# A change to a kernel

A Trainium2 kernel in raw Bass. Each change is traced through the code before it is run; then its result is given, and at the end why.

## The inputs

From the reference program:

~~~python
kernel_name = 'mk_macaron_d2_jaxref_r8_5f0de3'
~~~

The reference program's inputs, by name, type and shape:

~~~text
L0_attn_tokens: float32 [4, 512, 128]
L0_attn_norm_w: float32 [128]
L0_attn_Wq: float32 [128, 1024]
L0_attn_Wkv: float32 [128, 2048]
L0_attn_Wout: float32 [1024, 128]
L0_attn_Wg: float32 [128, 16]
L0_ffn_W1: float32 [512, 128]
L0_ffn_b1: float32 [512]
L0_ffn_W2: float32 [128, 512]
L0_ffn_b2: float32 [128]
L1_attn_ln_gamma: float32 [128]
L1_attn_ln_beta: float32 [128]
L1_attn_w_qkv: float32 [3072, 128]
L1_attn_w_out: float32 [128, 1024]
L1_attn_b_out: float32 [128]
L1_ffn_Wg: float32 [128, 8]
L1_ffn_bg: float32 [8]
L1_ffn_W1: float32 [8, 128, 512]
L1_ffn_W2: float32 [8, 512, 128]
L1_ffn_W3: float32 [8, 128, 512]
~~~

## The kernel

This version passes the check below. Parts that the changes do not touch are left out, as marked.

~~~python
import math
from contextlib import ExitStack
import concourse.bass as bass
from concourse import mybir
from concourse.bass import ds
F32 = mybir.dt.float32
F16 = mybir.dt.float16
BF16 = mybir.dt.bfloat16
I32 = mybir.dt.int32
U32 = mybir.dt.uint32
ALU = mybir.AluOpType
ACT = mybir.ActivationFunctionType
AX = mybir.AxisListType
PHASES = ("ffn", "attn0", "ffn", "moe", "attn1", "moe")
def macaron_block(nc: bass.Bass, ins, out, phases):
    tokens = ins["L0_attn_tokens"]
    NB, SEQ, D = tokens.shape
    P = 128
    TOK = NB * SEQ
    NT = TOK // P
    TPB = SEQ // P
    CH = 512
    NCH = TOK // CH
    TPC = CH // P
    INNER = ins["L0_attn_Wq"].shape[1]
    HEADS = ins["L0_attn_Wg"].shape[1]
    DH = INNER // HEADS
    PAIRS = HEADS // 2
    ITEMS = NB * PAIRS
    DFF = ins["L0_ffn_W1"].shape[0]
    FB = DFF // P
    EXPERTS, _, H = ins["L1_ffn_W1"].shape
# ... lines 33 to 35 left out
    HNT = NT // PARTS
    HCH = NCH // PARTS
    HT = (TOPK * TOK // PARTS + EXPERTS * (P - 1)) // P
# ... lines 39 to 43 left out
    EXP_LIFT = 4.0
# ... lines 45 to 47 left out
    with ctx:
        def sb(name, shape, dt):
            return ctx.enter_context(nc.sbuf_tensor(name, shape, dt))
        def sem(name):
            return ctx.enter_context(nc.semaphore(name))
# ... lines 53 to 58 left out
        identh = sb("identh", [P, P], F16)
        mask_qk = sb("mask_qk", [P, CH], F32)
        tri = sb("tri", [P, 3, P], F16)
        lift = sb("lift", [P, 1], F32)
        ones32 = sb("ones32", [P, P], F32)
        onesh = sb("onesh", [P, P], F16)
        sel = sb("sel", [P, P], F16)
        before = sb("before", [P, P], F16)
# ... lines 67 to 119 left out
        def carve(shape, dt):
            size = math.prod(shape)
            words = size if dt in (F32, I32, U32) else size // 2
            at = used[0]
            used[0] += words
            assert used[0] <= ARENA, used[0]
            v = arena[:, at:at + words]
            if dt != F32:
                v = v.bitcast(dt)
            names = "abcdef"[:len(shape)]
            if len(shape) > 1:
                v = v.rearrange(f"p ({' '.join(names)}) -> p {' '.join(names)}",
                                **{c: s for c, s in zip(names, shape)})
            return v
# ... lines 134 to 144 left out
        VH = carve([RING, TPB, 2, DH + 2], F16)
        VL = carve([RING, TPB, 2, DH], F16)
        PCOLS = 1280
        walk_at = used[0]
        P32 = carve([2, PCOLS], F32)
# ... lines 150 to 162 stand in the diff
        BIG = 60000.0
        used[0] = 18224
# ... lines 165 to 204 left out
        ps = ctx.enter_context(nc.psum_tensor("ps", [P, 8, CH], F32))
# ... lines 206 to 237 left out
        s_pool_step = sem("pool_step")
# ... lines 239 to 275 left out
        s_v_hi = sem("v_hi")
        s_v_lo = sem("v_lo")
# ... lines 278 to 287 stand in the diff
        s_ph_pool = sem("ph_pool")
        s_ph_last = sem("ph_last")
# ... lines 290 to 335 left out
            def step(ins):
                n[0] += 1
                ins.then_inc(chain, 1)
                eng.wait_ge(chain, n[0])
# ... lines 340 to 413 left out
        def hidden(f, c, k):
            u = NCH * FB * f + FB * c + k
            if f == 0:
                return u, HH_0[:, c % 2, k, :], HL_0[:, c % 2, k, :]
# ... lines 418 to 424 stand in the diff
        def seq_of(j):
            return j // PAIRS
        def run_items(body, turns):
            for t in turns:
# ... lines 429 to 433 left out
        KEY_AT = {k: UNIT_AT[u] + at for u, unit in enumerate(EXP_UNITS) for k, at in unit}
        TLAGS = (0, 1, 2, 3)
        OUT_LAG = 8
        def run_tiles(m, stages, carried):
            for t in range(ETILES + TLAGS[-1]):
                for f, lag in zip(stages, TLAGS):
                    if f is not None and 0 <= t - lag < ETILES:
# ... lines 441 to 452 left out
        def _(sp):
# ... lines 454 to 459 left out
            sp.dma_start(f_in[:, 0], ins["L0_ffn_W1"].rearrange("(c p) d -> p c d", p=P)).then_inc(s_f_in, 16)
            sp.dma_start(f_in[:, 1], ins["L0_ffn_W2"].rearrange("p (c f) -> p c f", c=FB)).then_inc(s_f_in, 16)
            x_in = tokens.rearrange("b (t p) d -> p (b t) d", p=P)
            for c in range(1, NCH):
                sp.dma_start(X[:, TPC * c:TPC * (c + 1), :], x_in[:, TPC * c:TPC * (c + 1), :]).then_inc(s_x_in[c], 16)
            for dst, src in small:
                sp.dma_start(dst, src, allow_slow_non_contiguous=True).then_inc(s_small_in, 16)
            for i, (src, dst, _, _, _) in enumerate(heads):
                sp.dma_start(dst, src).then_inc(s_wa_in[i], 16)
            sp.dma_start(wg_in[:, 0:HEADS], ins["L0_attn_Wg"]).then_inc(s_wa_in[4], 16)
            sp.dma_start(wg_in[:, HEADS:HEADS + EXPERTS], ins["L1_ffn_Wg"]).then_inc(s_wa_in[4], 16)
            def expert_block(i):
                src = experts[i][0]
                if i == 0:
                    sp.wait_ge(s_wa_lo, 2)
                elif i == 1:
                    sp.wait_ge(s_lo_pool, 2)
                else:
                    sp.wait_ge(s_lo_pool, 2 + 4 * (i - 1))
# ... lines 479 to 482 left out
                sp.dma_start(dst, src).then_inc(s_e_in[i % 2], 16)
            def second_layer():
                sp.wait_ge(s_lo_pool, 2 + 4 * len(experts))
                flat = stage[:].rearrange("p a b -> p (a b)")
                sp.dma_start(flat[:, 0:3 * INNER].rearrange("p (c d) -> p c d", d=D), wqkv1).then_inc(s_w1_in, 16)
                sp.dma_start(flat[:, 3 * INNER:4 * INNER], wout1).then_inc(s_w1_in, 16)
            def rows_out(n, c):
                sp.wait_ge(s_ln_xn, NORM_NO[n, c])
                at = c % HCH * CH
                sp.dma_start(x_rows[c // HCH][at:at + CH].rearrange("(p t) d -> p t d", t=TPC),
                             XN[:, TPC * c:TPC * (c + 1), :]).then_inc(s_x_rows[c // HCH], 16)
            def results_in(m, h):
                for k in range(YRING):
                    sp.wait_ge(s_y_out[k], moved(m, k, HT * (h + 1)))
                for c in range(HCH * h, HCH * (h + 1)):
                    for j in range(TOPK):
                        at = j * TOK + c * CH
                        sp.dma_start(Yt[:, c, j], y_rows[at:at + CH].rearrange("(p t) d -> p t d", t=TPC)
                                     ).then_inc(s_y_got[c], 16)
# ... lines 502 to 507 stand in the diff
                        sp.wait_ge(s_o_lo, j + 1)
                        if j >= 1:
                            sp.wait_ge(s_op_ps, j)
                        sp.dma_start_transpose(OT.rearrange("p k i d -> p (k i) d"), OS.rearrange("p k c -> p (k c)")
                                               ).then_inc(s_o_turned, 16)
                    if a == 0 and t == 0:
                        expert_block(0)
                    if a == 0 and t == 1:
                        expert_block(1)
                    if a == 0 and t in (6, 10, 14, 18):
                        expert_block((t - 6) // 4 + 2)
                    if a == 0 and t == 27:
                        second_layer()
                    if t in ROWS_OUT[a]:
                        rows_out(*ROWS_OUT[a][t])
                run_items(body, range(TURNS))
            ROWS_OUT = ({21: (3, 0), 29: (3, 1)}, {14: (5, 0), 22: (5, 1), 30: (5, 2)})
            def end_loads():
                for k in range(YRING):
                    sp.wait_ge(s_y_out[k], moved(1, k, ETILES))
                for j in range(TOPK):
                    at = j * TOK + HCH * CH
                    sp.dma_start(Yt[:, HCH, j], y_rows[at:at + CH].rearrange("(p t) d -> p t d", t=TPC)
                                 ).then_inc(s_y_end[0][j], 16)
                sp.wait_ge(s_x_moe, TOPK * (NCH + HCH + 1))
                sp.dma_start(x_out[:, TPC * HCH:TPC * (HCH + 1), :], X[:, TPC * HCH:TPC * (HCH + 1), :]
                             ).then_inc(s_out_done, 16)
            x_out = out.rearrange("b (t p) d -> p (b t) d", p=P)
            def stored(h):
                for c in range(HCH * h, HCH * (h + 1)):
                    sp.wait_ge(s_x_moe, TOPK * (NCH + c + 1))
                    sp.dma_start(x_out[:, TPC * c:TPC * (c + 1), :], X[:, TPC * c:TPC * (c + 1), :]
# ... lines 540 to 550 left out
            sp.wait_ge(s_out_done, 16 * (NCH - 1))
            sp.wait_ge(s_act_done, 16)
        @block.gpsimd
        def _(pool):
# ... lines 555 to 560 left out
            g.tensor_copy(identh[:], ident[:]).then_inc(s_const_pool, 1)
# ... lines 562 to 566 left out
            def rstd_of(n, c):
# ... lines 568 to 572 left out
                if twice is None:
# ... lines 574 to 597 left out
            def attention_set():
                g.memset(MX, 0.0)
# ... lines 600 to 614 stand in the diff
                    ins_ = g.affine_select(out=tri_2[:, j], in_=tri_2[:, j], pattern=[[1, P]], compare_op=ALU.is_ge,
# ... lines 616 to 631 stand in the diff
                step(g.memset(onesh[:], 1.0))
                g.affine_select(out=before[:], in_=onesh[:], pattern=[[1, P]], compare_op=ALU.is_gt, fill=0.0,
                                base=0, channel_multiplier=-1)
                g.iota(iota_e[:], pattern=[[0, HNT], [1, EXPERTS]], base=0, channel_multiplier=0,
                       allow_small_or_imprecise_dtypes=True)
                g.iota(T32[:, 0:P], pattern=[[1, P]], base=0, channel_multiplier=0, allow_small_or_imprecise_dtypes=True)
                g.iota(T32[:, P:P + HNT], pattern=[[CH, HCH], [1, TPC]], base=1, channel_multiplier=TPC,
                       allow_small_or_imprecise_dtypes=True)
                for h in range(PARTS):
                    g.iota(pad_row[:, HT * h:HT * (h + 1)], pattern=[[P, HT]],
# ... lines 642 to 647 left out
                step(g.affine_select(out=upto[:], in_=upto[:], pattern=[[1, EXPERTS], [-1, EXPERTS]],
# ... lines 649 to 661 left out
            def attention(a, turns=range(TURNS)):
                def body(t):
                    p, m, s, v, o, z = items(t)
                    if s is not None:
                        j = ITEMS * a + s
                        b = s & 1
                        for u in range(3 if s < ITEMS - 1 else 2):
                            cols = slice(UNIT_AT[u], UNIT_AT[u] + UNIT_W[u])
                            if u == 0:
                                pool.wait_ge(s_ph_act, j + 1)
                            elif s == ITEMS - 1:
                                pool.wait_ge(s_ph_last, 2 * a + 1)
                            else:
                                pool.wait_ge(s_ex_p, 3 * j + u + 1)
                                g.tensor_copy(PH[:, b, :, cols], P32[:, :, cols]).then_inc(s_ph_pool, 1)
                                pool.wait_ge(s_ph_pool, 2 * (j - a) + u)
                            g.tensor_tensor(PL[:, b, :, cols], P32[:, :, cols], PH[:, b, :, cols], ALU.subtract
                                            ).then_inc(s_pl, 1)
                    if a == 0 and t == 0:
                        step_rows()
                    if a == 0 and t == 0:
                        score_steps()
                        head_low(3)
                        routing_tables()
                    if a == 1 and t == 0:
                        x_added(1, 0)
                        x_added(1, 1)
                    if a == 1 and 2 <= t < 6:
                        x_added(1 + t // 2, t % 2)
                    if a == 0:
                        for q in quarters(t):
                            quarter_low(q)
                    if t - 2 in STATS[a]:
                        n, c = STATS[a][t - 2]
                        if n == 2:
                            base_add(n, c, b2h[:])
                        if n == 4:
                            base_add(n, c, bout[:])
                    if t in STATS[a]:
                        rstd_of(*STATS[a][t])
                run_items(body, turns)
# ... lines 703 to 745 left out
        def _(act):
            a_ = nc.scalar
            a_.dma_start(X[:, 0:TPC, :], tokens.rearrange("b (t p) d -> p (b t) d", p=P)[:, 0:TPC, :]).then_inc(s_x_in[0], 16)
            for r in (0, 32):
                a_.dma_start(T32[r:r + 1], ins["L0_ffn_b1"].rearrange("(a n) -> a n", a=1)).then_inc(s_b1_in, 16)
# ... lines 751 to 767 left out
            def hidden_high(f, c, k):
# ... lines 769 to 774 left out
                a_.activation(hi, ps[:, up_bank(f, c, k), :], ACT.Relu).then_inc(s_h_hi, 1)
# ... lines 776 to 779 left out
            def gate_exp(c):
                act.wait_ge(s_g_ps, c + 1)
                a_.activation(gates[:, TPC * c:TPC * (c + 1), :].rearrange("p a b -> p (a b)"),
                              ps[:, gate_bank(c), 0:TPC * HEADS], ACT.Exp, scale=-1.0 / W_UP).then_inc(s_g_exp, 1)
            def head_high(i):
# ... lines 785 to 789 left out
                else:
                    a_.activation(src, src, ACT.Copy, scale=up).then_inc(s_e_up, 1)
            def quarter_high(q):
# ... lines 793 to 795 left out
                a_.activation(src, src, ACT.Copy, scale=W_UP).then_inc(s_e_up, 1)
# ... lines 797 to 827 left out
            a_.activation(WGh[:], wg_in[:, 0:HEADS], ACT.Copy, scale=W_UP).then_inc(s_wa_hi, 1)
            a_.activation(RGh[:], wg_in[:, HEADS:HEADS + EXPERTS], ACT.Copy, scale=W_UP).then_inc(s_wa_hi, 1)
            def chosen_exp(m, h):
                w = PARTS * m + h
                act.wait_ge(s_r_exp, 2 * w + 1)
                a_.activation(wts[:, 1, :], wts[:, 0, :], ACT.Tanh, scale=0.5).then_inc(s_r_exp, 1)
            def attention(a, turns=range(TURNS)):
                base = a * ITEMS
                act.wait_ge(s_att_set, 1)
                def body(t):
                    p, m, s, v, o, z = items(t)
                    def exps(u):
                        j = base + s
                        act.wait_ge(s_st_ps, 3 * j + u + 1)
                        if s >= 1:
                            act.wait_ge(s_pl, 3 * (j - 1) - a + u + 1)
                        a_.activation(P32[:, :, UNIT_AT[u]:UNIT_AT[u] + UNIT_W[u]], ps[:, 4:6, 0:UNIT_W[u]], ACT.Exp,
                                      bias=lift[:]).then_inc(s_ex_p, 1)
                    def p_high():
# ... lines 847 to 850 left out
                        a_.activation(PH[:, s & 1, :, 0:CH], P32[:, :, 0:CH], ACT.Copy).then_inc(s_ph_act, 1)
                    def p_high_last(u):
# ... lines 853 to 855 left out
                        a_.activation(PH[:, s & 1, :, cols], P32[:, :, cols], ACT.Copy).then_inc(s_ph_last, 1)
                    def q_high():
                        j = base + p
                        act.wait_ge(s_q_ps, j + 1)
                        if p >= RING:
                            act.wait_ge(s_st_ps, 3 * (j - RING) + 3)
                        a_.activation(QKh[:, p % RING, 0], ps[:, qv_bank(a, p), :], ACT.Copy, scale=1.0 / W_UP).then_inc(s_q_hi, 1)
                    def k_high():
                        j = base + p
                        act.wait_ge(s_k_ps, j + 1)
                        a_.activation(QKh[:, p % RING, 1], ps[:, k_bank(a, p), :], ACT.Copy, scale=1.0 / W_UP).then_inc(s_k_hi, 1)
                    def output_high():
# ... lines 868 to 871 left out
                        a_.activation(OS[:, 0], O32.rearrange("p a x d -> p (a x d)"), ACT.Copy).then_inc(s_o_hi, 1)
                    def v_high():
                        j = base + p
                        act.wait_ge(s_v_ps, j + 1)
                        if p >= RING:
                            act.wait_ge(s_av_ps, j - RING + 1)
# ... lines 878 to 889 stand in the diff
                        exps(0)
                    if last:
                        p_high()
                    if p is not None:
                        q_high()
                        k_high()
                    if o is not None:
                        output_high()
                    if s is not None:
# ... lines 899 to 903 left out
                    if p is not None:
# ... lines 905 to 910 left out
                        gate_exp(c)
                    if s is not None:
# ... lines 913 to 920 stand in the diff
                        head_high(3)
                    if a == 0:
                        for q in quarters(t):
                            quarter_high(q)
                    if t == ITEMS + 1:
                        chosen_exp(a, 0)
                run_items(body, turns)
# ... lines 928 to 961 left out
            def second_high(i):
                act.wait_ge(s_w_tp, i + 1)
                hi, lo, src, up = second_weights(i)
                a_.activation(hi, src, ACT.Copy, scale=up).then_inc(s_w_hi, 1)
            def moe(m):
                a_.activation(fsm[:, 1, 0:1], fsm[:, 0, 0:1], ACT.Silu)
                def token_high(t, w):
# ... lines 969 to 971 left out
                    a_.activation(XTt[:, t % 2, 0], ps[:, 0, 0:P], ACT.Copy).then_inc(s_t_hi, 1)
                def gate(t, w):
# ... lines 974 to 978 left out
                    a_.activation(SA[:, t % 2, :], ps[:, 1, :], ACT.Silu, scale=wup[:, t:t + 1]).then_inc(s_a_sb, 1)
# ... lines 980 to 985 left out
                def result(t, w):
# ... lines 987 to 990 left out
                    a_.activation(YS[:, k, :], ps[:, 5, 0:D], ACT.Copy, scale=0.5 / W_UP).then_inc(s_y_sb, 1)
# ... lines 992 to 999 left out
            for j in range(TOPK):
                at = j * TOK + 3 * CH
# ... lines 1002 to 1008 left out
        def _(dve):
# ... lines 1010 to 1114 left out
            def x_moe(m, c):
                xs = X[:, TPC * c:TPC * (c + 1), :]
                dve.wait_ge(s_y_got[c], 16 * TOPK * (m + 1))
                for j in range(TOPK):
                    if j == 0:
                        dve.wait_ge(s_x_half, NCH * m + c + 1)
# ... lines 1121 to 1127 stand in the diff
                def body(t):
                    p, m, s, v, o, z = items(t)
# ... lines 1130 to 1147 stand in the diff
                        v_.scalar_tensor_tensor(QKl[:, r, 0], ps[:, qv_bank(a, p), :], 1.0 / W_UP, QKh[:, r, 0], ALU.mult,
                                                ALU.subtract).then_inc(s_q_lo, 1)
# ... lines 1150 to 1163 left out
                    def v_low():
                        r = p % RING
                        dve.wait_ge(s_v_hi, base + p + 1)
                        v_.scalar_tensor_tensor(VL[:, r].rearrange("p a b c -> p (a b) c"),
                                                ps[:, qv_bank(a, p), :].rearrange("p (a c) -> p a c", a=2 * TPB),
                                                1.0 / W_UP,
                                                VH[:, r].rearrange("p a b c -> p (a b) c")[:, :, 0:DH],
                                                ALU.mult, ALU.subtract
                                                ).then_inc(s_v_lo, 1)
                    def evacuate(x):
                        j = base + v
                        n_ = fb + (4 if a == 0 else 2) * v + (2 if a == 0 else 1) * x
                        dve.wait_ge(s_av_ps if x == 1 else s_av0_ps, j + 1)
                        o3 = ps[:, OUT_BANK[x], 0:TPB * (DH + 1)].rearrange("p (a b) -> p a b", a=TPB)
                        den = o3[:, :, DH]
                        if a == 0:
                            q = seq_of(v) * TPB
                            h = (v % PAIRS) * 2 + x
                            dve.wait_ge(s_g_one, seq_of(v) + 1)
                            v_.tensor_tensor(osc[:, 0, x], den, gates[:, q:q + TPB, h], ALU.mult).then_inc(s_o_f, 1)
                            n_ += 1
                            dve.wait_ge(s_o_f, n_)
                            den = osc[:, 0, x]
                        v_.reciprocal(osc[:, 1, x], den).then_inc(s_o_f, 1)
                        dve.wait_ge(s_o_f, n_ + 1)
                        if v >= 1:
                            dve.wait_ge(s_o_lo, j)
                        ins_ = v_.tensor_tensor(O32[:, :, x], o3[:, :, 0:DH],
                                                osc[:, 1, x].unsqueeze(2).broadcast_to([P, TPB, DH]), ALU.mult)
                        if x == 1:
                            ins_.then_inc(s_o_ev, 1)
                    def add_out():
# ... lines 1196 to 1198 left out
                            dve.wait_ge(s_x_based, 2 * NCH + q + 1)
                        xs = X[:, q * TPB:(q + 1) * TPB, :]
# ... lines 1201 to 1213 stand in the diff
                    if t == ITEMS + 1:
                        counts_half(a, 0)
                    if o is not None:
                        output_low()
                    if z is not None and z % PAIRS == PAIRS - 1:
# ... lines 1219 to 1226 stand in the diff
                        hidden_low(1, n, c)
                    if kind == "down":
# ... lines 1229 to 1231 left out
                    if kind == "route":
                        route(n, c)
# ... lines 1234 to 1240 stand in the diff
                        places_half(a, 0, 0)
                        tiles_half(a, 0)
                    if v is not None:
                        evacuate(0)
                        evacuate(1)
                    if s == ITEMS - 1:
                        p_low_last()
# ... lines 1248 to 1253 stand in the diff
                        stats(*STATS[a][t])
                    if t == ITEMS + 1:
                        spread_half(a, 0)
                    if t == ITEMS + 2:
                        weights_half(a, 0)
                    if t == ITEMS + 3:
                        homes_half(a, 0)
                    if t == TURNS - 1:
                        stats(2 + 3 * a, 3)
                run_items(body, turns)
# ... lines 1264 to 1317 left out
            def index_half(m, h):
                w = PARTS * m + h
                at = slice(HT * h, HT * (h + 1))
# ... lines 1321 to 1323 left out
                v_.tensor_copy(row_i[:, 0, at], row_f[:, 0, :]).then_inc(s_r_index, 1)
            def tiles_half(m, h):
                at = slice(HT * h, HT * (h + 1))
# ... lines 1327 to 1331 left out
                v_.tensor_copy(tile_ei[:, at], tile_e[:, 1, 0:HT]).then_inc(s_r_tile, 1)
# ... lines 1333 to 1345 left out
            def homes_half(m, h):
                w = PARTS * m + h
                at = slice(HT * h, HT * (h + 1))
# ... lines 1349 to 1356 left out
                v_.tensor_copy(row_i[:, 1, at], row_f[:, 3, :]).then_inc(s_r_home, 1)
# ... lines 1358 to 1361 left out
                v_.tensor_scalar(wup[:, at], wrow, 1.0 / W_UP, None, ALU.mult).then_inc(s_r_weight, 1)
# ... lines 1363 to 1397 left out
            def carried(m, t):
                if t == 0:
                    attention(m, range(TURNS - 1, TURNS))
                if m == 0:
# ... lines 1402 to 1427 left out
                    if t == 38:
                        stats(4, 0)
# ... lines 1430 to 1436 stand in the diff
                    if t == 3:
                        route(1, 3)
# ... lines 1439 to 1443 left out
            def moe(m):
# ... lines 1445 to 1461 left out
                                     GH[:, g].rearrange("p a b -> p (a b)"), ALU.subtract).then_inc(s_g_lo, 1)
# ... lines 1463 to 1468 stand in the diff
                xs = X[:, TPC * c:TPC * (c + 1), :]
# ... lines 1470 to 1476 left out
        def _(pe):
            mm = nc.tensor.matmul
# ... lines 1479 to 1483 left out
            def split_mm(dst, sh, sl, mh, ml, inc=None):
                mm(dst, sh, mh, start=True, stop=False)
                mm(dst, sh, ml, start=False, stop=False)
                ins_ = mm(dst, sl, mh, start=False, stop=True)
                if inc is not None:
                    ins_.then_inc(inc, 1)
                return ins_
            def up(f, c, k):
# ... lines 1492 to 1502 left out
                mm(ps[:, bank, :], F1[:, k, :], XTl[:, c * CH:(c + 1) * CH], start=False, stop=True).then_inc(s_up_ps, 1)
# ... lines 1504 to 1530 left out
            for k in range(2):
                ins_ = mm(ps[:, 0, k:k + 1], ones32[:], fsm[:, k, 0:1], start=True, stop=True)
# ... lines 1533 to 1542 left out
            for c in range(NCH):
# ... lines 1544 to 1555 left out
                if c == 1:
                    pe.wait_ge(s_f_got, 2)
# ... lines 1558 to 1564 stand in the diff
                    p, m, s, v, o, z = items(t)
                    def project_q():
# ... lines 1567 to 1576 left out
                    def project_k():
                        if p > LAGS[3]:
                            pe.wait_ge(s_o_ev, base + p - LAGS[3])
# ... lines 1580 to 1584 left out
                    def project_v():
# ... lines 1586 to 1589 left out
                        for i in range(TPB):
                            k = seq_of(p) * SEQ + i * P
                            tok = slice(k, k + P)
                            split_mm(ps[:, qv_bank(a, p), i * P:(i + 1) * P], XTh[:, tok], XTl[:, tok], WVh[:, hp], WVl[:, hp],
                                     s_v_ps if i == TPB - 1 else None)
                    def filled():
                        kind, n, c = fill(a, t)
                        if kind is None:
                            return
                        if p is None:
                            pe.wait_ge(s_o_ev, base + min(t - LAGS[3], ITEMS))
# ... lines 1601 to 1612 left out
                    def maxima(u):
                        j, r = base + m, m % RING
                        if u == 0:
                            if m == 0 and a == 0:
# ... lines 1617 to 1625 stand in the diff
                                rows = slice(x * DH, (x + 1) * DH)
                                ins_ = mm(ps[:, 2 + x, at:at + (i + 1) * P], QKh[rows, r, 0, i * P:(i + 1) * P],
# ... lines 1628 to 1645 stand in the diff
                            pe.wait_ge(s_k_lo, j + 1)
                        if u or s >= 1:
                            pe.wait_ge(s_ex_p, 3 * j + u)
                        if a == 0 and s == 0 and u == 0:
                            pe.wait_ge(s_tri_set, 1)
                            pe.wait_ge(s_x_ffn, NCH - 1)
                        for n_, (k, at) in enumerate(EXP_UNITS[u]):
                            w = SEQ - k * P
                            blk = slice(k * P, (k + 1) * P)
                            for part in range(3):
                                for x in range(2):
                                    rows = slice(x * DH, (x + 1) * DH)
                                    keys = (QKl if part == 1 else QKh)[rows, r, 1, blk]
                                    queries = (QKl if part == 2 else QKh)[rows, r, 0, k * P:SEQ]
                                    mm(ps[:, 4 + x, at:at + w], keys, queries, start=(n_ == 0 and part == 0),
                                       stop=False)
                            if w > P:
                                for x in range(2):
                                    rows = slice(x * DH, (x + 1) * DH)
                                    mm(ps[:, 4 + x, at + P:at + w], sel[rows], NM[rows, s & 1, (k + 1) * P:SEQ],
                                       start=False, stop=False)
                            for g_, (c, n) in enumerate(zip(TRI_AT, TRI_W)):
                                for x in range(2):
                                    rows = slice(x * DH, (x + 1) * DH)
                                    ins_ = mm(ps[:, 4 + x, at + c:at + c + n], tri[rows, g_],
                                              NM[rows, s & 1, k * P + c:k * P + c + n], start=False,
                                              stop=(n_ == len(EXP_UNITS[u]) - 1 and g_ == len(TRI_AT) - 1))
                        ins_.then_inc(s_st_ps, 1)
                    def outputs(x):
                        j, r, b = base + v, v % RING, v & 1
                        bank = OUT_BANK[x]
                        if x == 0:
                            pe.wait_ge(s_pl, 3 * j + 3 - a - (v == ITEMS - 1))
                            if v == ITEMS - 1:
# ... lines 1680 to 1684 left out
                        elif p is not None:
                            pe.wait_ge(s_k_lo, base + p + 1)
                        for i in range(TPB):
                            c = i * (DH + 1)
                            for k in range(i + 1):
                                at = KEY_AT[k] + (i - k) * P
                                ph_, pl_ = PH[:, b, x, at:at + P], PL[:, b, x, at:at + P]
                                mm(ps[:, bank, c:c + DH + 1], ph_, VH[:, r, k, x, 0:DH + 1], start=(k == 0), stop=False)
                                mm(ps[:, bank, c:c + DH], ph_, VL[:, r, k, x, :], start=False, stop=False)
                                ins_ = mm(ps[:, bank, c:c + DH + 1], pl_, VH[:, r, k, x, 0:DH + 1], start=False,
                                          stop=(k == i))
                        ins_.then_inc(s_av_ps if x == 1 else s_av0_ps, 1)
                    def project_out():
# ... lines 1698 to 1703 left out
                        for i in range(TPB):
                            dst = ps[:, PROJ_BANK, i * D:(i + 1) * D]
                            mm(dst, OT[:, 0, i], WOh[:, hp], start=(hp == 0 and i == 0), stop=False)
                            mm(dst, OT[:, 0, i], WOl[:, hp], start=False, stop=False)
                            ins_ = mm(dst, OT[:, 1, i], WOh[:, hp], start=False, stop=(hp == PAIRS - 1 and i == TPB - 1))
# ... lines 1709 to 1738 stand in the diff
                    if t == ITEMS + 2:
                        sums_half(a, 0)
                    if t == ITEMS + 3:
                        weights_half(a, 0)
                run_items(body, turns)
            def ranks_half(m, h):
# ... lines 1745 to 1747 left out
                mm(ps[:, bank, 0:HNT * EXPERTS], before[:], hoth.rearrange("p t e -> p (t e)"), start=True, stop=False)
                mm(ps[:, bank, HNT * EXPERTS:(HNT + 1) * EXPERTS], onesh[:], hoth[:, 0, :], start=False, stop=False)
                for t in range(HNT):
                    n_ = HNT - t - (t == 0)
                    ins_ = mm(ps[:, bank, (t + 1) * EXPERTS:(t + 1 + n_) * EXPERTS].rearrange("p (t e) -> p t e", e=EXPERTS),
                              onesh[:], hoth[:, t, :].unsqueeze(1).broadcast_to([P, n_, EXPERTS]), start=False,
                              stop=(t == HNT - 1))
                ins_.then_inc(s_r_rank, 1)
            def sums_half(m, h):
                w = PARTS * m + h
                for j in (1, 0):
                    pe.wait_ge(s_r_row, TOPK * w + 2 - j)
                    sets = 1 + j
                    for t in range(HNT):
                        ins_ = mm(ps[:, SUM_BANK[h], 0:sets * HT], in_row[:, j * HNT + t, :],
# ... lines 1763 to 1788 left out
            def carried(m, t):
                if t == 0:
                    attention(m, range(TURNS - 1, TURNS))
                if m == 0:
# ... lines 1793 to 1819 left out
                        second_turned(t // 2 - 12)
                    if t == 42:
# ... lines 1822 to 1828 stand in the diff
                    if t == 3:
                        route(1, 3)
                    routed(1, t - 4)
            def moe(m):
                pe.wait_ge(s_r_tile, PARTS * m + 1)
                offsets = []
                def load_offsets(t):
                    _, at = nc.values_load_multi_w_load_instructions(
# ... lines 1837 to 1839 left out
                    offsets.extend(at)
# ... lines 1841 to 1870 left out
                def down(t, w):
# ... lines 1872 to 1876 left out
                    for f in range(HB):
                        wh = E2h[:].rearrange("p e c d -> p (e c d)")[:, ds(e + f * D, D)]
                        wl = E2l[:].rearrange("p e c d -> p (e c d)")[:, ds(e + f * D, D)]
                        mm(dst, GH[:, g, f, :], wh, start=(f == 0), stop=False)
                        mm(dst, GH[:, g, f, :], wl, start=False, stop=False)
                        ins_ = mm(dst, GL[:, g, f, :], wh, start=False, stop=(f == HB - 1))
                    ins_.then_inc(s_y_ps, 1)
# ... lines 1884 to 1889 stand in the diff
    import numpy as _np
    import concourse.bacc as _bacc
# ... lines 1892 to 1899 left out
    shape = inputs["L0_attn_tokens"].shape
# ... lines 1901 to 1903 left out
~~~

## The check

Each version is built for the chip and then run in the instruction-level simulator with its race detector on. The run must end, and the outputs must be finite and agree with the reference within bounds. A version can fail by a data race, a semaphore race, a deadlock, NaN or inf, wrong values, a read of memory that it has not written, or a refusal by the build. The simulator fills memory that was never written with NaN and refuses most reads of bytes that still belong to an earlier tile. The race detector takes semaphore waits and drains, with what follows from them, as order. Queue order serves between TensorE's matmuls and transposes, except in the row-tile case below; on another engine it does not order a compute instruction's write after an earlier compute instruction's read, whatever the distance. It also counts as data races, when nothing orders them, two engines on one PSUM bank and 32-partition quadrant, reads included; two matmuls from different row tiles of one tiling mode into one bank and quadrant; and two Pool instructions in which different Q7 cores both read or both write the same 16 partitions, the cores being counted from each operand's start partition. A wait on an engine's compute instruction covers its earlier compute instructions. Most reads of SBUF or PSUM bytes last written under another tensor's name are refused, padding included.

## Change 1, to the kernel above

~~~diff
--- before.py
+++ after.py
@@ -150,13 +150,12 @@
         PH = carve([2, 2, PCOLS], F16)
         PL = carve([2, 2, PCOLS], F16)
         NM = carve([2, CH], F16)
-        MX = carve([TPB, 2, DH], F16)
+        MX = carve([2, TPB, 2, DH], F16)
         O32 = carve([TPB, 2, DH], F32)
         tri_2 = QKl[:, RING - 1, 0, 0:3 * P].rearrange("p (a b) -> p a b", a=3)
         OS = carve([2, CH], F16)
         OT = T32[:].bitcast(F16).rearrange("p (k i d) -> p k i d", k=2, i=TPB)
         osc = carve([2, 2, TPB], F32)
-        masked = carve([2, CH], BF16)
         MX_DONE = (0, 2, 6, 8)
         TRI_AT = (0, DH - 2, 2 * (DH - 2))
         TRI_W = (DH - 2, DH - 2, P - 2 * (DH - 2))
@@ -278,10 +277,10 @@
         s_att_set = sem("att_set")
         s_tri_set = sem("tri_set")
         s_mx_set = sem("mx_set")
+        s_mask_set = sem("mask_set")
         s_mx_ps = sem("mx_ps")
         s_mx_red = sem("mx_red")
-        s_nm_ps = sem("nm_ps")
-        s_nm_sb = sem("nm_sb")
+        s_nm_in = sem("nm_in")
         s_st_ps = sem("st_ps")
         s_ex_p = sem("ex_p")
         s_ph_act = sem("ph_act")
@@ -418,7 +417,7 @@
             return u, HH_1[:, k, :], HL_1[:, k, :]
         def halves(f, c):
             return (HH_0[:, c % 2], HL_0[:, c % 2]) if f == 0 else (HH_1, HL_1)
-        LAGS = (0, 1, 2, 3, 4, 5)
+        LAGS = (0, 0, 2, 3, 4, 5)
         TURNS = ITEMS + LAGS[-1]
         def items(t):
             return tuple(t - lag if 0 <= t - lag < ITEMS else None for lag in LAGS)
@@ -502,6 +501,18 @@
             def attention(a):
                 base = a * ITEMS
                 def body(t):
+                    if 1 <= t <= ITEMS:
+                        m = t - 1
+                        j = base + m
+                        sp.wait_ge(s_mx_red, 8 * (j + 1))
+                        if j == 0:
+                            sp.wait_ge(s_mx_set, 3)
+                        else:
+                            sp.wait_ge(s_nm_in, 16 * j)
+                        if m >= 2:
+                            sp.wait_ge(s_st_ps, 3 * (j - 2) + 3)
+                        sp.dma_start_transpose(NM[:, m & 1].rearrange("p (i q) -> p i q", i=TPB),
+                                               MX[:, m & 1].rearrange("p i x d -> p (i x d)")).then_inc(s_nm_in, 16)
                     o = items(t)[4]
                     if o is not None:
                         j = base + o
@@ -600,15 +611,15 @@
                 g.memset(VH, 1.0).then_inc(s_att_set, 1)
             def attention_masks():
                 step(g.memset(sel[:], 0.0))
-                step(g.memset(sel[0:1], 1.0))
-                step(g.memset(sel[DH:DH + 1], 1.0))
-                g.memset(lift[:], EXP_LIFT)
+                step(g.memset(sel[0:1], -1.0))
+                step(g.memset(sel[DH:DH + 1], -1.0))
                 step(g.memset(mask_qk[:], 0.0))
                 step(g.affine_select(out=mask_qk[:, CH - P:CH], in_=mask_qk[:, CH - P:CH], pattern=[[-1, P]],
                                      compare_op=ALU.is_ge, fill=NEG, base=0, channel_multiplier=1))
+                g.memset(lift[:], EXP_LIFT).then_inc(s_mask_set, 1)
             def score_steps():
-                g.memset(tri[:], BIG)
-                step(g.memset(tri_2, BIG))
+                g.memset(tri[:], -BIG)
+                step(g.memset(tri_2, -BIG))
                 for j, c in enumerate(TRI_AT):
                     g.affine_select(out=tri[:, j], in_=tri[:, j], pattern=[[1, P]], compare_op=ALU.is_ge, fill=0.0,
                                     base=-c, channel_multiplier=-1)
@@ -616,16 +627,16 @@
                                            fill=0.0, base=DH - c, channel_multiplier=-1)
                 step(ins_)
                 step(g.tensor_copy(tri[DH:P], tri_2[DH:P]))
-                step(g.memset(tri[0:1], 1.0))
-                g.memset(tri[DH:DH + 1], 1.0).then_inc(s_tri_set, 1)
+                step(g.memset(tri[0:1], -1.0))
+                g.memset(tri[DH:DH + 1], -1.0).then_inc(s_tri_set, 1)
                 pool.wait_ge(s_tri_set, 1)
             def step_rows():
-                rows = MX[:, :, :, 1:DH - 1]
+                rows = MX.rearrange("p b i x d -> p (b i) x d")[:, :, :, 1:DH - 1]
                 pool.wait_ge(s_att_set, 1)
                 for n_, c in enumerate(TRI_AT):
                     if n_ > 0:
                         pool.wait_ge(s_mx_set, n_)
-                    g.affine_select(out=rows, in_=rows, pattern=[[0, TPB], [0, 2], [1, DH - 2]],
+                    g.affine_select(out=rows, in_=rows, pattern=[[0, 2 * TPB], [0, 2], [1, DH - 2]],
                                     compare_op=ALU.not_equal, fill=BIG, base=c, channel_multiplier=-1
                                     ).then_inc(s_mx_set, 1)
             def routing_tables():
@@ -878,12 +889,6 @@
                         a_.activation(VH[:, p % RING, :, :, 0:DH],
                                       ps[:, qv_bank(a, p), :].rearrange("p (a b c) -> p a b c", a=TPB, b=2), ACT.Copy,
                                       scale=1.0 / W_UP).then_inc(s_v_hi, 1)
-                    def minus_max():
-                        j = base + m
-                        act.wait_ge(s_nm_ps, j + 1)
-                        if m >= 2:
-                            act.wait_ge(s_st_ps, 3 * (j - 2) + 3)
-                        a_.activation(NM[:, m & 1], ps[:, 2, :], ACT.Copy, scale=-1.0).then_inc(s_nm_sb, 1)
                     kind, n, c = fill(a, t)[:3]
                     last = s == ITEMS - 1
                     if s is not None:
@@ -913,8 +918,6 @@
                         exps(2)
                     if last:
                         p_high_last(2)
-                    if m is not None:
-                        minus_max()
                     if t - 1 in STATS[a]:
                         normed(*STATS[a][t - 1])
                     if a == 0 and t == 0:
@@ -1121,7 +1124,7 @@
                     else:
                         dve.wait_ge(s_x_moe, TOPK * (NCH * m + c) + j)
                     v_.tensor_tensor(xs, xs, Yt[:, c, j], ALU.add).then_inc(s_x_moe, 1)
-            def attention(a, turns=range(TURNS)):
+            def attention(a, turns=range(TURNS), projections_too=True, maxima_too=True):
                 base = a * ITEMS
                 fb = 4 * ITEMS * a
                 dve.wait_ge(s_att_set, 1)
@@ -1130,18 +1133,16 @@
                     def maxima(u):
                         j = base + m
                         dve.wait_ge(s_mx_ps, 3 * j + u + 1)
-                        if u == 0 and m >= 1:
-                            dve.wait_ge(s_nm_ps, j)
-                        n_ = 8 * j + MX_DONE[u]
+                        if j == 0 and u == 0:
+                            dve.wait_ge(s_mask_set, 1)
+                        if u == 0 and j >= 2:
+                            dve.wait_ge(s_nm_in, 16 * (j - 1))
                         for i, at in MAX_UNITS[u]:
                             w = P * (i + 1)
                             for x in range(2):
-                                n_ += 1
-                                if n_ >= 3:
-                                    dve.wait_ge(s_mx_red, n_ - 2)
-                                v_.tensor_tensor_reduce(masked[:, x, 0:w], ps[:, 2 + x, at:at + w],
+                                v_.tensor_tensor_reduce(ps[:, 2 + x, at:at + w], ps[:, 2 + x, at:at + w],
                                                         mask_qk[:, CH - w:CH], 1.0, NEG, ALU.add, ALU.max,
-                                                        accum_out=MX[:, i, x, 0:1]).then_inc(s_mx_red, 1)
+                                                        accum_out=MX[:, m & 1, i, x, 0:1]).then_inc(s_mx_red, 1)
                     def q_low():
                         j, r = base + p, p % RING
                         dve.wait_ge(s_q_hi, j + 1)
@@ -1201,13 +1202,11 @@
                         v_.scalar_tensor_tensor(xs, ps[:, PROJ_BANK, :].rearrange("p (t d) -> p t d", t=TPB), 1.0 / W_UP, xs,
                                                 ALU.mult, ALU.add).then_inc(s_x_att, 1)
                     kind, n, c = fill(a, t)[:3]
-                    if m is not None:
-                        maxima(0)
-                    if p is not None:
+                    if p is not None and projections_too:
                         q_low()
                         k_low()
-                    if m is not None:
-                        maxima(1)
+                    if m is not None and maxima_too:
+                        maxima(0)
                     if t == ITEMS + 3:
                         index_half(a, 0)
                         weight_sets(a, 0)
@@ -1219,8 +1218,8 @@
                         add_out()
                     if t == ITEMS + 1:
                         ranks_half(a, 0)
-                    if m is not None:
-                        maxima(2)
+                    if m is not None and maxima_too:
+                        maxima(1)
                     if kind == "turn":
                         turned_x(n, c)
                     if kind == "up":
@@ -1234,7 +1233,7 @@
                     if t == ITEMS:
                         chosen_half(a, 0)
                         hot_half(a, 0)
-                    if p is not None:
+                    if p is not None and projections_too:
                         v_low()
                     if t == ITEMS + 2:
                         rows_half(a, 0, 0)
@@ -1248,6 +1247,8 @@
                     if t == ITEMS + 1:
                         rows_half(a, 0, 1)
                         places_half(a, 0, 1)
+                    if m is not None and maxima_too:
+                        maxima(2)
                     if a == 0 and t == 0:
                         gate_low()
                     if t in STATS[a]:
@@ -1430,7 +1431,7 @@
                     if t == 42:
                         turned_x(4, 0)
                     if t == 44:
-                        attention(1, range(1))
+                        attention(1, range(1), maxima_too=False)
                 else:
                     if t == 2:
                         turned_x(5, 3)
@@ -1463,6 +1464,7 @@
                 run_tiles(m, (token_low, product, product_low, None), carried)
             attention(0, range(TURNS - 1))
             moe(0)
+            attention(1, range(1), projections_too=False)
             attention(1, range(1, TURNS - 1))
             moe(1)
             for c in range(HCH, NCH):
@@ -1558,7 +1560,7 @@
                 if c >= 1:
                     down(0, c - 1)
             pe.wait_ge(s_wa_lo, 2)
-            def attention(a, turns=range(TURNS)):
+            def attention(a, turns=range(TURNS), projections_too=True, maxima_too=True):
                 base = a * ITEMS
                 pe.wait_ge(s_att_set, 1)
                 def body(t):
@@ -1617,9 +1619,7 @@
                                 pe.wait_ge(s_h_lo, NCH * FB)
                             pe.wait_ge(s_q_hi, j + 1)
                             pe.wait_ge(s_k_hi, j + 1)
-                            if m >= 1:
-                                pe.wait_ge(s_nm_sb, j)
-                        else:
+                        if j or u:
                             pe.wait_ge(s_mx_red, 8 * j + MX_DONE[u])
                         for n_, (i, at) in enumerate(MAX_UNITS[u]):
                             for x in range(2):
@@ -1628,18 +1628,10 @@
                                           QKh[rows, r, 1, 0:(i + 1) * P], start=(n_ == 0),
                                           stop=(n_ == len(MAX_UNITS[u]) - 1))
                         ins_.then_inc(s_mx_ps, 1)
-                    def max_rows():
-                        pe.wait_ge(s_mx_red, 8 * (base + m) + 8)
-                        if m == 0:
-                            pe.wait_ge(s_mx_set, 3)
-                        for i in range(TPB):
-                            ins_ = mm(ps[:, 2, i * P:(i + 1) * P], MX[:, i].rearrange("p x d -> p (x d)"), identh[:],
-                                      start=True, stop=True)
-                        ins_.then_inc(s_nm_ps, 1)
                     def scores(u):
                         j, r = base + s, s % RING
                         if u == 0:
-                            pe.wait_ge(s_nm_sb, j + 1)
+                            pe.wait_ge(s_nm_in, 16 * (j + 1))
                             if a == 1 and s == 0:
                                 pe.wait_ge(s_y_sb, ETILES)
                             pe.wait_ge(s_q_lo, j + 1)
@@ -1709,30 +1701,27 @@
                         ins_.then_inc(s_op_ps, 1)
                     if s is not None:
                         scores(0)
-                    if m is not None:
-                        maxima(0)
-                    if p is not None:
+                    if p is not None and projections_too:
                         project_q()
                         project_k()
                     if s is not None:
                         scores(1)
-                    if m is not None:
-                        maxima(1)
+                    if m is not None and maxima_too:
+                        maxima(0)
                     if z is not None:
                         project_out()
-                    if p is not None:
+                    if p is not None and projections_too:
                         project_v()
                     filled()
                     if s is not None:
                         scores(2)
-                    if m is not None:
-                        maxima(2)
+                    if m is not None and maxima_too:
+                        maxima(1)
                     if v is not None:
                         outputs(0)
-                    if m is not None:
-                        max_rows()
-                    if v is not None:
                         outputs(1)
+                    if m is not None and maxima_too:
+                        maxima(2)
                     if t == ITEMS:
                         pe.wait_ge(s_v_lo, base + ITEMS)
                         ranks_half(a, 0)
@@ -1822,7 +1811,7 @@
                         pe.wait_ge(s_w_lo, 8)
                         turned_x(4, 0)
                     if t == 44:
-                        attention(1, range(1))
+                        attention(1, range(1), maxima_too=False)
                 else:
                     if t == 2:
                         turned_x(5, 3)
@@ -1884,6 +1873,7 @@
                 run_tiles(m, (turned_token, up, turned_product, down), carried)
             attention(0, range(TURNS - 1))
             moe(0)
+            attention(1, range(1), projections_too=False)
             attention(1, range(1, TURNS - 1))
             moe(1)
 def kernel(**inputs):
~~~

### Trace

1. Hunks in order.
 - Carve: `MX` gains a slot axis, `masked` goes.
 - Semaphores: `s_mask_set` and `s_nm_in` come, `s_nm_ps` and `s_nm_sb` go.
 - `LAGS[1]` goes from 1 to 0.
 - SP gains a DMA transpose from `MX` to `NM`.
 - Pool: `sel`, `tri` and their rows 0 and 64 change sign; `lift` is set last with an increment; `step_rows` covers both slots.
 - ACT: `minus_max` is removed.
 - DVE: the reduce writes `ps` banks 2 and 3 in place; maxima(0/1/2) move later; two flags are added.
 - PE: `max_rows` is removed, the maxima move, the same flags are added. On DVE and PE, turn 0 of attention 1 is split in two calls.

2. Space, with TPB=4 and DH=64. `MX` grows from 256 to 512 words, and `masked` gives back 2*512/2 = 512. The carve run ends 256 words earlier. `O32`, `OS` and `osc` move up 256 words into bytes this same run owned. `used[0] = 18224` starts the next region unchanged. Whether a left-out carve overlays the middle of the run is not visible.

3. Sign. Old: row 0 gave 1 * (-max), and the step rows gave BIG * (-BIG). New: -1 * max and (-BIG) * BIG. The products are equal, and 60000 fits fp16. The `affine_select` fills of 0.0 have no sign. `sel` is 0 outside rows 0 and 64. The values agree.

4. Transpose layout. The input `MX[:, m & 1]` is [128, (i x d)=512] and the output `NM` is [128, 4, 128]: NM[xd, i, q] = MX[q, i, xd], what the four matmuls with identity produced. The Trainium skill's DMA page asks for a 2-byte dtype, an SBUF destination, partitions in multiples of 16, 32-byte alignment and HWDGE. fp16, 128 partitions and SP satisfy all but the unseen alignment; the growth of `MX` is 1024 bytes, so alignment after it is kept. Its shape form matches the existing `OS` to `OT` call. Both transposes are issued from SP, so there is one transposing stream.

5. Is every source byte written? `g.memset(MX, 0.0)` precedes the `VH` memset with `s_att_set`. `step_rows` has pattern [0,8],[0,2],[1,62], matching the merged view. SP waits `s_mx_set` 3 at j=0. Column 0 is written by DVE, and SP waits `s_mx_red` 8(j+1). Column 63 stays 0. DVE waited `s_att_set`.

6. Slot reuse in `MX`. At j=2, DVE waits `s_nm_in` 16, the transpose of j=0; at j=3, 32; at j=31, 480. The DMA read of j-2 is complete each time. Could two DMAs share the count? SP waits `s_nm_in >= 16*j` before issuing j, so only one is in flight.

7. Slot reuse in `NM`. For m>=2 SP waits `s_st_ps` 3(j-2)+3, all units of scores(j-2). For a=1, m=0 and 1 lack that wait. But SP waits `s_mx_red` 8(j+1); those reductions waited on `s_mx_ps` from PE maxima issued after every score of attention 0, and a wait on an instruction covers its earlier ones. The order follows. ITEMS = NB*PAIRS; parity continuity needs it even, which the old `NM` slots needed too, and the turn tables (rows out eight turns apart) fit it.

8. PSUM in place. `tensor_tensor_reduce` has one PSUM input, `mask_qk` in SBUF and an fp32 PSUM output, which is legal for VectorE. PE unit u waits `s_mx_red` 8j+{0,2,6} before overwriting banks 2 and 3. Unit sizes 2, 4 and 2 match MX_DONE. For j=u=0 no earlier reduction exists. DVE unit u+1 waits `s_mx_ps`, so PE and DVE never share the banks. Within a unit the writes are disjoint, so the dropped `n_ - 2` waits, which guarded `masked`, are not needed.

9. Does `mask_qk` arrive in time for turn 0? Its affine_select is stepped, then `lift` increments `s_mask_set`; DVE waits it at j=0, u=0. `lift` and `sel` are first read in turn 2, behind PE's `s_tri_set` wait, which the increment at the end of `score_steps` meets. The call order of `attention_masks` is left out, but it has to come before for the old reads.

10. Same-turn dependency. PE turn t: scores(0), project_q and project_k, scores(1), maxima(0) waiting `s_q_hi` and `s_k_hi` j+1. ACT does exps(0), q_high, k_high, all fed by earlier PE work. DVE q_low and k_low come before its maxima(0). DVE maxima(1) waits PE maxima(1), which stands after filled and scores(2), exactly where old maxima(2) stood on both engines. DVE evacuate waits outputs(1), which now precedes PE maxima(2); DVE maxima(2) comes after evacuate. No cycle.

11. SP as a bottleneck. NM(t-2) is issued in SP turn t-1 and gates PE turn t. An expert block at SP turn T delays NM(T), needed at PE turn T+2. The `OS` transpose issued in SP turn T+1 is needed by project_out in PE turn T+2, the same deadline, so blocks at 6 to 18 and 27 add nothing new. New exposure is T=0 and 1, before the first `OS` transpose: block 1 waits `s_lo_pool` 2. `head_low(3)` runs in Pool turn 0; later blocks wait 2 + 4 per expert, which suggests the 2 are head increments. The bodies are left out.

12. Removed waits. `max_rows` carried `s_mx_red` and `s_mx_set`; both are on SP now. `minus_max` carried `s_nm_ps` and `s_st_ps`; `scores` waits `s_nm_in` 16(j+1), so `NM` is whole.

13. Split turn 0, a=1. The flags guard projections and maxima, but `filled()`, the kind branches and `stats` run twice on DVE and PE. Would counts double? That needs `fill(1, 0)` or `STATS[1]` to have an entry at 0. Pool adds chunk 1 only in its turn 0, and 4,0 is handled in carried turns 38 to 42, so nothing appears ready at turn 0. The tables are left out. Every other printed branch needs s, v, o, z, a later t or a == 0. The two calls together give each projection and maximum once.

14. Banks 2 and 3 in turn 0. For a=0 maxima(0) waits `s_h_lo` NCH*FB. Where p is None, fill work waits on `s_o_ev`, like project_k for p > LAGS[3], pointing to the output banks. For a=1, maxima follow `moe(0)` with nothing between, as in the old turn 1.

15. No printed line fails. The riskiest access is SP's read of `MX` and write of `NM`, closed by `s_mx_red` 8(j+1), `s_nm_in` 16(j-1) and `s_st_ps`. The residual risk is the repeated turn 0 and the unseen fill tables, with an SP stall second. The forecast is a pass.

Verdict before the run: it passes the check (chance of passing: 75 in 100).

### Result

The version passed the check. It also gave the right result on a Trainium2 chip.

## Why change 1 passed

A near version failed with a data race:

~~~text
RaceCondition: Single-core race (core 0)
READ(mask_qk) without proper synchronization with prior op WRITE(mask_qk) which is Pool instruction #44, but this READ is only synchronized with Pool instructions through #39.
Prior Instruction I-649 :  PL Memset out=[dt.float32@mask_qk_set:[[512, 128], [1, 512]]] mode=Const constant=0  update:S[pool_step]++1
[cut]
~~~

From that version to this one:

~~~diff
--- before.py
+++ after.py
@@ -278,4 +278,5 @@
         s_tri_set = sem("tri_set")
         s_mx_set = sem("mx_set")
+        s_mask_set = sem("mask_set")
         s_mx_ps = sem("mx_ps")
         s_mx_red = sem("mx_red")
@@ -613,8 +614,8 @@
                 step(g.memset(sel[0:1], -1.0))
                 step(g.memset(sel[DH:DH + 1], -1.0))
-                g.memset(lift[:], EXP_LIFT)
                 step(g.memset(mask_qk[:], 0.0))
                 step(g.affine_select(out=mask_qk[:, CH - P:CH], in_=mask_qk[:, CH - P:CH], pattern=[[-1, P]],
                                      compare_op=ALU.is_ge, fill=NEG, base=0, channel_multiplier=1))
+                g.memset(lift[:], EXP_LIFT).then_inc(s_mask_set, 1)
             def score_steps():
                 g.memset(tri[:], -BIG)
@@ -1133,4 +1134,6 @@
                         j = base + m
                         dve.wait_ge(s_mx_ps, 3 * j + u + 1)
+                        if j == 0 and u == 0:
+                            dve.wait_ge(s_mask_set, 1)
                         if u == 0 and j >= 2:
                             dve.wait_ge(s_nm_in, 16 * (j - 1))
~~~

The weakest place is the first read of `mask_qk`. With `LAGS[1]` at 0, DVE's `maxima(0)` runs in turn 0, and nothing printed there except the new wait orders it after Pool's writes of the mask.

In the near version, the checker reported `READ(mask_qk)` against Pool instruction #44, the `Memset` of `mask_qk`. The reader was ordered only through Pool #39. The message cuts off the reading instruction; likely it is the first `tensor_tensor_reduce`, which takes `mask_qk[:, CH - w:CH]`.

The differing lines close it. Pool does `step(g.memset(mask_qk[:], 0.0))`, then the stepped `affine_select`, then `g.memset(lift[:], EXP_LIFT).then_inc(s_mask_set, 1)`. DVE does `dve.wait_ge(s_mask_set, 1)` at `j == 0 and u == 0`. The wait covers Pool's earlier instructions, and both mask writes are also waited for by `step`. Later reads follow that wait.

The rule comes from the message and the check's text: a cross-engine read needs a wait reaching the writer. The Trainium skill's overview says the same of independent engines. In the first kernel the read came a turn later, so likely a wait in between covered it; that wait is not identifiable from the printed lines.

The new transpose holds through `s_mx_red` 8(j+1) before it, `s_nm_in` 16(j+1) before `scores`, and `s_nm_in` 16(j-1) before `MX` slot reuse.

The trace in hindsight. The forecast was right. Step 9 decided it: it asked about `mask_qk` in turn 0 and named the stepped `affine_select` and the wait on `s_mask_set`, the near version's fault exactly.

Step 7 is false in "parity continuity needs it even, which the old `NM` slots needed too". The first kernel's attention 1 writes of `NM` waited `s_nm_ps`, from PE work issued after every score of attention 0. In this version PE's maxima likewise follow all those scores, which waited for every transpose, so an odd ITEMS would be ordered too.

Steps 2, 4, 9, 11, 13 and 14 rested partly on left-out lines: overlays, alignment, the call order, `s_lo_pool`, the `fill` and `STATS` tables, `filled()`. The simulator pass settles these for the check, and the chip's right result shows no harm seen there.

To carry over. When a change moves an engine's first read of a constant table to an earlier turn, look for a wait by that engine that reaches the last write of the table. Do not rely on waits that the later position happened to inherit.
